# A change to a kernel

A Trainium2 kernel in Tile for eight cores. Each change is traced through the code before it is run; then its result is given, and at the end why.

## The inputs

From the reference program:

~~~python
kernel_name = 'mk_sandwich_d1_jaxref_r8_29403e'
_drawn_inputs = setup_float32
def setup_float32(seed: int=0):
    np.random.seed(seed)
    _w = jnp.asarray
    def _L0_attn_setup():
        import jax, jax.numpy as jnp
        import numpy as np
        import math
        B, L, D, H = (32, 64, 512, 32)
        HD = D // H
        key = jax.random.key(0)
        ks = jax.random.split(key, 9)
        s = 1.0 / math.sqrt(D)
        return {'x': jax.random.normal(ks[0], (B, L, D), jnp.float32), 'Wq': jax.random.normal(ks[1], (D, D), jnp.float32) * s, 'bq': jax.random.normal(ks[2], (D,), jnp.float32) * s, 'Wk': jax.random.normal(ks[3], (D, D), jnp.float32) * s, 'bk': jax.random.normal(ks[4], (D,), jnp.float32) * s, 'Wv': jax.random.normal(ks[5], (D, D), jnp.float32) * s, 'bv': jax.random.normal(ks[6], (D,), jnp.float32) * s, 'Wo': jax.random.normal(ks[7], (D, D), jnp.float32) * s, 'bo': jax.random.normal(ks[8], (D,), jnp.float32) * s}
    _L0_attn_in = _L0_attn_setup()
    def _L0_ffn_setup():
        import jax, jax.numpy as jnp
        import numpy as np
        THRESH_FACTOR = 0.7
        def _bitlinear(x, w, scale):
            w_abs = jnp.abs(w)
            thr = jnp.mean(w_abs) * THRESH_FACTOR
            wq = jnp.sign(w) * (w_abs > thr).astype(w.dtype)
            w_scaled = wq * scale
            return jnp.einsum('bsd,od->bso', x, w_scaled)
        key = jax.random.key(0)
        k1, k2, k3, k4 = jax.random.split(key, 4)
        dim, hidden = (512, 2048)
        x = jax.random.normal(k1, (2, 256, dim), dtype=jnp.float32)
        gate_w = jax.random.normal(k2, (hidden, dim), dtype=jnp.float32) / np.sqrt(dim)
        up_w = jax.random.normal(k3, (hidden, dim), dtype=jnp.float32) / np.sqrt(dim)
        down_w = jax.random.normal(k4, (dim, hidden), dtype=jnp.float32) / np.sqrt(hidden)
        return {'x': x, 'gate_w': gate_w, 'gate_scale': jnp.ones((hidden, 1), jnp.float32), 'up_w': up_w, 'up_scale': jnp.ones((hidden, 1), jnp.float32), 'down_w': down_w, 'down_scale': jnp.ones((dim, 1), jnp.float32)}
    _L0_ffn_in = _L0_ffn_setup()
    _d = {'L0_attn_x': _L0_attn_in['x'], 'L0_attn_Wq': _L0_attn_in['Wq'], 'L0_attn_bq': _L0_attn_in['bq'], 'L0_attn_Wk': _L0_attn_in['Wk'], 'L0_attn_bk': _L0_attn_in['bk'], 'L0_attn_Wv': _L0_attn_in['Wv'], 'L0_attn_bv': _L0_attn_in['bv'], 'L0_attn_Wo': _L0_attn_in['Wo'], 'L0_attn_bo': _L0_attn_in['bo'], 'L0_ffn_gate_w': _L0_ffn_in['gate_w'], 'L0_ffn_gate_scale': _L0_ffn_in['gate_scale'], 'L0_ffn_up_w': _L0_ffn_in['up_w'], 'L0_ffn_up_scale': _L0_ffn_in['up_scale'], 'L0_ffn_down_w': _L0_ffn_in['down_w'], 'L0_ffn_down_scale': _L0_ffn_in['down_scale']}
    _x0 = _d['L0_attn_x']
    _d['L0_attn_x'] = jax.random.normal(jax.random.fold_in(jax.random.key(0), 1), (2, 512, 512), dtype=_x0.dtype)
    del _x0
    return _d
def setup_float32(seed=0):
    import zlib
    import numpy as np
    out = dict(_drawn_inputs(seed))
    spreads = {'L0_ffn_gate_scale': (1.0, 0.2),
     'L0_ffn_up_scale': (1.0, 0.2),
     'L0_ffn_down_scale': (1.0, 0.2)}
    factors = {}
    for name, (base, spread) in spreads.items():
        noise = np.random.default_rng([zlib.crc32(name.encode()), seed]).standard_normal(out[name].shape)
        drawn = base * np.exp(spread * noise) if base else spread * noise
        out[name] = jnp.asarray(drawn.astype(out[name].dtype))
    for name, factor in factors.items():
        out[name] = (out[name] * factor).astype(out[name].dtype)
    return out
def setup_inputs():
    return {k: jnp.asarray(v).astype(jnp.bfloat16) for k, v in setup_float32(0).items()}
~~~

## The kernel

This version passes the check below.

~~~python
import concourse.bass as bass
from concourse import mybir
BF = mybir.dt.bfloat16
F32 = mybir.dt.float32
I32 = mybir.dt.int32
ET = mybir.EngineType
ALU = mybir.AluOpType
ACTF = mybir.ActivationFunctionType
AX = mybir.AxisListType
RG = [list(range(8))]
ALL = ("core_a", "core_b", "hbm")
HG = ("core_b", "hbm")
BIG = -1.0e30
SAFE = 75.0
def input_shard_spec():
    return {
        "L0_attn_x": (None, ALL, None),
        "L0_attn_Wq": (HG, None), "L0_attn_bq": (HG,),
        "L0_attn_Wk": (HG, None), "L0_attn_bk": (HG,),
        "L0_attn_Wv": (HG, None), "L0_attn_bv": (HG,),
        "L0_attn_Wo": (ALL, None),
        "L0_ffn_gate_w": (ALL, None),
        "L0_ffn_up_w": (ALL, None), "L0_ffn_up_scale": (ALL, None),
        "L0_ffn_down_w": (None, ALL),
    }
def kernel(tc, ins, outs):
    nc = tc.nc
    out = outs[0]
    V, A, T, G, S = nc.vector, nc.scalar, nc.tensor, nc.gpsimd, nc.sync
    with (
        tc.sbuf_pool(name="const", bufs=1) as cp,
        tc.sbuf_pool(name="sb", bufs=1) as sb,
        tc.sbuf_pool(name="work", bufs=2) as wk,
        tc.psum_pool(name="ps_s", bufs=2) as ps_s,
        tc.psum_pool(name="ps_o", bufs=1) as ps_o,
        tc.psum_pool(name="ps_m", bufs=2) as ps_m,
    ):
        man = tc.manual_schedule(engines={ET.Pool, ET.SP, ET.PE, ET.Activation, ET.DVE})
        man.__enter__()
        x = sb.tile([128, 512], BF, name="x")
        S.dma_start(out=x[:], in_=ins["L0_attn_x"].rearrange("b t d -> (b t) d"))
        A.preload_act_table_set("natural_log_exp_and_others")
        wqkv = sb.tile([128, 3, 512], BF, name="wqkv")
        for i, n in enumerate(("Wk", "Wq", "Wv")):
            S.dma_start(out=wqkv[:, i, :], in_=ins["L0_attn_" + n][:, :])
        gw = sb.tile([128, 2, 512], BF, name="gw")
        S.dma_start(out=gw[:], in_=ins["L0_ffn_gate_w"].rearrange("(t p) d -> p t d", p=128))
        uw = sb.tile([128, 2, 512], BF, name="uw")
        S.dma_start(out=uw[:], in_=ins["L0_ffn_up_w"].rearrange("(t p) d -> p t d", p=128))
        dw = sb.tile([128, 4, 256], BF, name="dw")
        S.dma_start(out=dw[:], in_=ins["L0_ffn_down_w"].rearrange("(t p) d -> p t d", p=128))
        vecs = cp.tile([128, 1], BF, name="vecs")
        with nc.allow_non_contiguous_dma("small vector"):
            S.dma_start(out=vecs[:, 0:1], in_=ins["L0_attn_bq"].rearrange("(p o) -> p o", o=1))
        bvr = cp.tile([1, 128], BF, name="bvr")
        S.dma_start(out=bvr[:], in_=ins["L0_attn_bv"].rearrange("(o d) -> o d", o=1))
        wo = sb.tile([64, 512], BF, name="wo")
        S.dma_start(out=wo[:], in_=ins["L0_attn_Wo"][:, :])
        gsr = cp.tile([16, 128], BF, name="gsr")
        S.dma_start(out=gsr[:], in_=ins["L0_ffn_gate_scale"].rearrange("(r p) o -> r (p o)", p=128))
        usb = cp.tile([128, 2], BF, name="usb")
        with nc.allow_non_contiguous_dma("small vector"):
            S.dma_start(out=usb[:], in_=ins["L0_ffn_up_scale"].rearrange("(t p) o -> p (t o)", p=128))
        scd = cp.tile([128, 512], BF, name="scd")
        S.dma_start(out=scd[:], in_=ins["L0_ffn_down_scale"].rearrange("h o -> (o h)").partition_broadcast(128))
        bor = cp.tile([1, 512], BF, name="bor")
        S.dma_start(out=bor[:], in_=ins["L0_attn_bo"].rearrange("(o d) -> o d", o=1))
        xh = []
        for h in range(2):
            t = sb.tile([64, 512], BF, name="xh%d" % h)
            for b in range(2):
                S.dma_start(out=t[32 * b:32 * b + 32, :], in_=ins["L0_attn_x"][b, 32 * h:32 * h + 32, :])
            xh.append(t)
        idn = cp.tile([128, 128], BF, name="idn")
        G.memset(idn[:], 1.0)
        G.affine_select(out=idn[:], in_=idn[:], compare_op=ALU.is_equal, fill=0.0, base=0,
                        pattern=[[-1, 128]], channel_multiplier=1)
        maskq = cp.tile([128, 128], BF, name="maskq")
        G.memset(maskq[:], 0.0)
        G.affine_select(out=maskq[:], in_=maskq[:], compare_op=ALU.is_ge, fill=BIG, base=0,
                        pattern=[[-1, 128]], channel_multiplier=1)
        maskk = cp.tile([128, 128], BF, name="maskk")
        G.memset(maskk[:], 0.0)
        G.affine_select(out=maskk[:], in_=maskk[:], compare_op=ALU.is_ge, fill=BIG, base=0,
                        pattern=[[1, 128]], channel_multiplier=-1)
        epst = cp.tile([128, 1], F32, name="epst")
        V.memset(epst[:], 1e-5)
        nhalf = cp.tile([128, 1], F32, name="nhalf")
        V.memset(nhalf[:], -0.5)
        onesf = cp.tile([128, 128], F32, name="onesf")
        V.memset(onesf[:], 1.0 / (2048 * 512))
        ones = cp.tile([128, 128], BF, name="ones")
        V.memset(ones[:], 1.0)
        sl = sb.tile([128, 2, 2, 256], BF, name="sl")
        V.memset(sl[:], 0.0)
        dpat = cp.tile([128, 2, 32], BF, name="dpat")
        V.memset(dpat[:], 0.0)
        for a in range(2):
            V.memset(dpat[:, a, 16 * a:16 * a + 16], 1.0)
        vz = sb.tile([128, 4, 4, 2, 32], BF, name="vz")
        V.memset(vz[:], 0.0)
        xg = sb.tile([128, 4, 8, 64], BF, name="xg")
        ms_all = sb.tile([128, 8, 3], F32, name="ms_all")
        og = [sb.tile([128, 8, 32], BF, name="og%d" % h) for h in range(2)]
        wgu = [[sb.tile([128, 8, 4, 128], BF, name="wgu%d%d" % (t, g)) for g in range(2)] for t in range(2)]
        wdn = [sb.tile([128, 8, 512], BF, name="wdn%d" % t) for t in range(2)]
        wot = sb.tile([128, 8, 4, 64], BF, name="wot")
        fin = [sb.tile([64, 8, 512], BF, name="fin%d" % h) for h in range(2)]
        cc_ctx = tc.collective(replica_groups=RG, sems=13,
                               shared_outs=[xg[:], ms_all[:], wot[:]] + [o[:] for o in og] + [f[:] for f in fin]
                               + [w[:] for r in wgu for w in r] + [w[:] for w in wdn])
        cc = cc_ctx.__enter__()
        sem = list(cc.sems)
        def gather(dst, src):
            n = dst
            nd = len(src.shape) - 1
            ax = " ".join("abc"[:nd])
            s = sem.pop()
            if nd > 1:
                dst = dst.rearrange("p r %s -> p r (%s)" % (ax, ax))
                src = src.rearrange("p %s -> p (%s)" % (ax, ax))
            cc.remote_dma_broadcast_einops(dst, src, remote_sem=s, repeat="R p f -> S p R f")
            cc.wait_inc(s, 16, acquire=[n])
        dm = cp.tile([128, 2, 8, 64], BF, name="dm")
        G.memset(dm[:], 1.0)
        for h in range(2):
            G.affine_select(out=dm[:, h].rearrange("p g (r t) -> p g r t", r=2),
                            in_=dm[:, h].rearrange("p g (r t) -> p g r t", r=2), compare_op=ALU.is_ge, fill=0.0,
                            base=32 * h, pattern=[[0, 8], [64, 2], [1, 32]], channel_multiplier=-1)
        def stats(src, nm):
            st = wk.tile([src.shape[0], 6], F32, name=nm + "st")
            V.bn_stats(out=st[:], in_=src)
            mv = wk.tile([src.shape[0], 2], F32, name=nm + "mv")
            V.bn_aggr(out=mv[:], in_=st[:])
            return mv
        mv = stats(x[:], "l1")
        pm = cp.tile([128, 2], F32, name="pm")
        V.reduce_sum(out=pm[:], in_=idn[:].rearrange("p (j a d) -> p a j d", j=4, a=2), axis=AX.XY)
        pmq = cp.tile([128, 2], F32, name="pmq")
        V.tensor_scalar(out=pmq[:], in0=pm[:], scalar1=0.25, scalar2=None, op0=ALU.mult)
        hself = cp.tile([128, 8], F32, name="hself")
        V.reduce_sum(out=hself[:], in_=idn[:].rearrange("p (h d) -> p h d", h=8), axis=AX.X)
        hsel = cp.tile([128, 8], BF, name="hsel")
        V.tensor_copy(out=hsel[:], in_=hself[:])
        lnv = wk.tile([128, 1], F32, name="lnv")
        A.activation(out=lnv[:], in_=mv[:, 1:2], func=ACTF.Ln, bias=epst[:])
        rs1 = wk.tile([128, 1], F32, name="rs1")
        A.activation(out=rs1[:], in_=lnv[:], func=ACTF.Exp, scale=-0.5)
        xn = sb.tile([128, 512], BF, name="xn")
        V.tensor_scalar(out=xn[:], in0=x[:], scalar1=mv[:, 0:1], scalar2=rs1[:], op0=ALU.subtract, op1=ALU.mult)
        wT = sb.tile([128, 3, 4, 128], BF, name="wT")
        def w_transpose(i, cpy):
            tq = ps_m.tile([128, 4, 128], BF, name="tq", tag="m")
            for k in range(4):
                T.transpose(tq[:, k, :], wqkv[:, i, 128 * k:128 * k + 128], idn[:])
            cpy(out=wT[:, i, :, :], in_=tq[:])
        def warm(n):
            wm = ps_m.tile([128, 512], F32, name="wm", tag="m")
            for _ in range(n):
                T.matmul(wm[:], lhsT=idn[:], rhs=wT[:, 0].rearrange("p k c -> p (k c)"), start=True, stop=True)
        w_transpose(0, A.copy)
        xnt = sb.tile([128, 8, 4, 64], BF, name="xnt")
        tps = [ps_s.tile([128, 3 if i == 0 else 1, 128], BF, name="tp%d" % i, tag="s") for i in range(2)]
        for k in range(4):
            T.transpose(tps[k // 3][:, k % 3, :], xn[:, 128 * k:128 * k + 128], idn[:])
        for b in range(2):
            for i, (cpy, k0, k1) in enumerate(((V.tensor_copy, 0, 3), (A.copy, 3, 4))):
                cpy(out=xnt[:, 4 * b:4 * b + 4, k0:k1, :],
                    in_=tps[i][:, :, 64 * b:64 * b + 64].unsqueeze(1).broadcast_to([128, 4, k1 - k0, 64]))
        s = sem.pop()
        cc.remote_dma_broadcast_einops(xg[:], xnt[:], remote_sem=s, rearrange="R p S k t -> S p k R t")
        cc.wait_inc(s, 16, acquire=[xg[:]])
        msum = sb.tile([128, 3], F32, name="msum")
        for i, w in enumerate((gw, uw)):
            junk = wk.tile([128, 1024], BF, name="junk")
            A.activation(out=junk[:], in_=w[:].rearrange("p a b -> p (a b)"), func=ACTF.Abs,
                         accum_out=msum[:, i:i + 1])
        V.tensor_reduce(out=msum[:, 2:3], in_=dw[:].rearrange("p a b -> p (a b)"), axis=AX.X, op=ALU.add,
                        apply_absolute_value=True)
        gather(ms_all[:], msum[:])
        w_transpose(1, A.copy)
        w_transpose(2, V.tensor_copy)
        raw = [sb.tile([128, 2, 4, 128], BF, name="raw%d" % t) for t in range(3)]
        def raw_gu(t, cpy):
            tr = ps_s.tile([128, 2, 4, 128], BF, name="tr", tag="s")
            for g, w in enumerate((gw, uw)):
                for k in range(4):
                    T.transpose(tr[:, g, k, :], w[:, t, 128 * k:128 * k + 128], idn[:])
            cpy(out=raw[t][:], in_=tr[:])
        raw_gu(0, V.tensor_copy)
        wot_s = sb.tile([128, 4, 64], BF, name="wot_s")
        tw = ps_m.tile([128, 4, 64], BF, name="tw", tag="m")
        for k in range(4):
            T.transpose(tw[:, k, :], wo[:, 128 * k:128 * k + 128], idn[0:64, 0:64])
        raw_gu(1, V.tensor_copy)
        A.copy(out=wot_s[:], in_=tw[:])
        gather(wot[:], wot_s[:])
        trd = ps_m.tile([128, 2, 4, 128], BF, name="trd", tag="m")
        for t in range(2):
            for d in range(4):
                T.transpose(trd[:, t, d, :], dw[:, d, 128 * t:128 * t + 128], idn[:])
        A.copy(out=raw[2][:], in_=trd[:])
        bqf = cp.tile([128, 1], F32, name="bqf")
        V.tensor_copy(out=bqf[:], in_=vecs[:])
        usf = cp.tile([128, 2], F32, name="usf")
        V.tensor_copy(out=usf[:], in_=usb[:])
        pms = ps_s.tile([128, 24], F32, name="pms", tag="s")
        T.matmul(pms[:], lhsT=onesf[:], rhs=ms_all[:].rearrange("p r c -> p (r c)"), start=True, stop=True)
        tg = ps_m.tile([128, 16], BF, name="tg", tag="m")
        T.transpose(tg[:], gsr[:], idn[0:16, 0:16])
        gsc = cp.tile([128, 16], F32, name="gsc")
        A.copy(out=gsc[:], in_=tg[:])
        mean = sb.tile([128, 3], F32, name="mean")
        V.reduce_sum(out=mean[:], in_=pms[:].rearrange("p (r c) -> p c r", r=8), axis=AX.X)
        thr = sb.tile([128, 2, 3], F32, name="thr")
        for s_ in range(2):
            V.tensor_scalar(out=thr[:, s_, :], in0=mean[:], scalar1=(0.7 if s_ == 0 else -0.7), scalar2=None,
                            op0=ALU.mult)
        def ternary_ops(t, i):
            dst = sb.tile([128, 512], BF, name="tern%d%d" % (t, i))
            src = (raw[t][:, i] if i < 2 else raw[2][:, t]).rearrange("p k c -> p (k c)")
            gt = sb.tile([128, 512], BF, name="gt%d%d" % (t, i))
            lt = sb.tile([128, 512], BF, name="lt%d%d" % (t, i))
            hi, lo = thr[:, 0, i:i + 1], thr[:, 1, i:i + 1]
            if i < 2:
                return dst, [
                    lambda: V.tensor_scalar(out=gt[:], in0=src, scalar1=hi, scalar2=None, op0=ALU.is_gt),
                    lambda: V.tensor_scalar(out=lt[:], in0=src, scalar1=lo, scalar2=None, op0=ALU.is_lt),
                    lambda: V.tensor_tensor(out=dst[:], in0=gt[:], in1=lt[:], op=ALU.subtract)]
            us = usf[:, t:t + 1]
            return dst, [
                lambda: V.tensor_scalar(out=gt[:], in0=src, scalar1=hi, scalar2=us, op0=ALU.is_gt, op1=ALU.mult),
                lambda: V.tensor_scalar(out=lt[:], in0=src, scalar1=lo, scalar2=us, op0=ALU.is_lt, op1=ALU.mult),
                lambda: V.tensor_tensor(out=gt[:], in0=gt[:], in1=lt[:], op=ALU.subtract),
                lambda: V.tensor_tensor(out=dst[:], in0=gt[:], in1=scd[:], op=ALU.mult)]
        w_c00, ops = ternary_ops(0, 0)
        for f in ops:
            f()
        qz = sb.tile([128, 2, 512], BF, name="qz")
        qT = sb.tile([128, 512], BF, name="qT")
        kT = sb.tile([128, 512], BF, name="kT")
        sq = sb.tile([128, 2, 512], BF, name="sq")
        pk = [ps_m.tile([128, 256], F32, name="pk%d" % i, tag="m") for i in range(2)]
        pq = [ps_o.tile([128, 256], F32, name="pq%d" % i, tag="po%d" % i) for i in range(2)]
        for i in range(2):
            for k in range(4):
                T.matmul(pk[i][:], lhsT=wT[:, 0, k, :], rhs=xg[:, k, 4 * i:4 * i + 4, :].rearrange("p r t -> p (r t)"),
                         start=(k == 0), stop=(k == 3))
        A.copy(out=kT[:, 0:256], in_=pk[0][:])
        V.tensor_copy(out=kT[:, 256:512], in_=pk[1][:])
        for i in range(2):
            for k in range(4):
                T.matmul(pq[i][:], lhsT=wT[:, 1, k, :],
                         rhs=xg[:, k, :, 32 * i:32 * i + 32], start=(k == 0), stop=(k == 3))
        A.activation(out=qT[:, 0:256], in_=pq[0][:], func=ACTF.Identity, bias=bqf[:])
        V.tensor_scalar(out=qT[:, 256:512], in0=pq[1][:], scalar1=bqf[:], scalar2=None, op0=ALU.add)
        A.activation(out=sq[:, 0, 0:256], in_=pq[0][:], func=ACTF.Square, bias=bqf[:])
        V.tensor_tensor(out=sq[:, 0, 256:512], in0=qT[:, 256:512], in1=qT[:, 256:512], op=ALU.mult)
        V.tensor_tensor(out=sq[:, 1, :], in0=kT[:], in1=kT[:], op=ALU.mult)
        for a in range(2):
            V.tensor_scalar(out=qz[:, a, :], in0=qT[:], scalar1=pmq[:, a:a + 1], scalar2=None, op0=ALU.mult)
        pv = ps_s.tile([128, 4, 128], F32, name="pv", tag="s")
        def v_proj(ts):
            for t in ts:
                for k in range(4):
                    T.matmul(pv[:, t, :], lhsT=xg[:, k, 2 * t:2 * t + 2, :].rearrange("p r t -> p (r t)"),
                             rhs=wT[:, 2, k, :], start=(k == 0), stop=False)
                T.matmul(pv[:, t, :], lhsT=ones[0:1, :], rhs=bvr[:], start=False, stop=True)
        v_proj((0, 1))
        pn = ps_m.tile([128, 2, 4, 8], F32, name="pn", tag="m")
        for i in (0, 1):
            for t in range(4):
                T.matmul(pn[:, i, t, :], lhsT=sq[:, i, 128 * t:128 * t + 128], rhs=hsel[:], start=True, stop=True)
        nmx = sb.tile([128, 2], BF, name="nmx")
        V.tensor_reduce(out=nmx[:], in_=pn[:].rearrange("p i t h -> p i (t h)"), axis=AX.X, op=ALU.max)
        pb = ps_m.tile([1, 2, 128], BF, name="pb", tag="m")
        for i in range(2):
            T.transpose(pb[:, i, :], nmx[:, i:i + 1], idn[:])
        v_proj((2, 3))
        for a in range(2):
            A.copy(out=vz[:, :, :, a, 16 * a:16 * a + 16],
                          in_=pv[:].rearrange("p t (j a d) -> p t j a d", j=4, a=2)[:, :, :, a, :])
        warm(4)
        bmx = sb.tile([1, 2], F32, name="bmx")
        V.tensor_reduce(out=bmx[:], in_=pb[:], axis=AX.X, op=ALU.max)
        flag = sb.tile([1, 1], I32, name="flag")
        V.tensor_scalar(out=flag[:], in0=bmx[:, 0:1], scalar1=bmx[:, 1:2], scalar2=0.98 * 16.0 * SAFE * SAFE,
                        op0=ALU.mult, op1=ALU.is_gt)
        fv = nc.values_load(flag[0:1, 0:1], engines=[ET.PE, ET.Activation, ET.DVE], min_val=0, max_val=1,
                            skip_runtime_bounds_check_because="flag is 0 or 1 by construction")
        slow_sem = tc.alloc_semaphore("slow")
        with tc.If(fv > 0):
            slow_attention(nc, tc, slow_sem, sb, ps_s, ps_o, ps_m, idn, qz, kT, vz, dpat, sl, maskq, maskk)
        def segs(u):
            if u < 2:
                return [(u, 0, 0), (u, 1, 256)]
            return [(a, kb, 256 * a + 128 * (kb - 2)) for a in range(2) for kb in (2, 3)]
        po = [None, None]
        units = [(h, jp, u) for h in range(2) for jp in range(2) for u in range(3)]
        sps, pts = {}, {}
        def s_unit(i):
            h, jp, u = units[i]
            ps = ps_s.tile([128, 2, 512], F32, name="ps", tag="s")
            for (a, kb, o) in segs(u):
                n = 256 - 64 * kb
                for jj in range(2):
                    g = slice(32 * (2 * jp + jj), 32 * (2 * jp + jj) + 32)
                    T.matmul(ps[:, jj, o:o + n], lhsT=kT[g, 128 * kb:128 * kb + 128],
                             rhs=qz[g, a, 256 * h + 64 * kb:256 * h + 256], start=True, stop=True,
                             tile_position=(g.start, 0))
            sps[i] = ps
        def e_unit(i):
            h, jp, u = units[i]
            ps = sps.pop(i)
            pt = wk.tile([128, 2, 512], BF, name="pt", bufs=4)
            if u < 2:
                A.activation(out=pt[:, :, 0:448], in_=ps[:, :, 0:448], func=ACTF.Exp)
                blk = pt[:].rearrange("p j (g c) -> p (j g) c", c=256)[:, :, 0:64]
            else:
                A.activation(out=pt[:].rearrange("p j (g c) -> p j g c", c=256)[:, :, :, 0:192],
                             in_=ps[:].rearrange("p j (g c) -> p j g c", c=256)[:, :, :, 0:192], func=ACTF.Exp)
                blk = pt[:].rearrange("p j (g c) -> p (j g) c", c=128)[:, :, 0:64]
            V.tensor_tensor(out=blk, in0=blk, in1=dm[:, h, 0:blk.shape[1], :], op=ALU.mult)
            pts[i] = pt
        def pv_unit(i):
            h, jp, u = units[i]
            pt = pts.pop(i)
            if jp == 0 and u == 0:
                po[h] = ps_o.tile([128, 2, 256], F32, name="po%d" % h)
                T.matmul(po[h][:].rearrange("p a q -> p (a q)"), lhsT=idn[:],
                         rhs=sl[:, h].rearrange("p a q -> p (a q)"), start=True, stop=False, skip_group_check=True)
            for (a, kb, o) in segs(u):
                n = 256 - 64 * kb
                for jj in range(2):
                    last = (u == 2 and a == 1 and kb == 3)
                    c0 = 64 * jp + 32 * jj
                    c1 = 64 * (1 - jp) + 32 * jj
                    T.matmul(po[h][c0:c0 + 32, 0, 64 * kb:256], lhsT=vz[:, kb, 2 * jp + jj, a, :],
                             rhs=pt[:, jj, o:o + n], start=False, stop=last, tile_position=(0, c0),
                             skip_group_check=True)
                    T.matmul(po[h][c1:c1 + 32, 1, 64 * kb:256], lhsT=dpat[:, a, :],
                             rhs=pt[:, jj, o:o + n], start=False, stop=last, tile_position=(0, c1),
                             skip_group_check=True)
        def normalise(h):
            lnd = wk.tile([128, 256], F32, name="lnd")
            A.activation(out=lnd[:], in_=po[h][:, 1, :], func=ACTF.Ln)
            rec = wk.tile([128, 256], F32, name="rec")
            A.activation(out=rec[:], in_=lnd[:], func=ACTF.Exp, scale=-1.0)
            ot = sb.tile([128, 256], BF, name="ot%d" % h)
            for i in range(2):
                r0, r1 = 64 * i, 64 * (1 - i)
                V.tensor_tensor(out=ot[r0:r0 + 64, :], in0=po[h][r0:r0 + 64, 0, :], in1=rec[r1:r1 + 64, :],
                                op=ALU.mult)
            s = sem.pop()
            cc.remote_dma_broadcast_einops(og[h][:], ot[:].rearrange("p (s t) -> p s t", s=8), remote_sem=s,
                                           rearrange="R p S f -> S p R f")
            cc.wait_inc(s, 16, acquire=[og[h][:]])
        def rstd(mv, nm):
            ve = wk.tile([64, 1], F32, name=nm + "ve")
            V.tensor_scalar(out=ve[:], in0=mv[:, 1:2], scalar1=1e-5, scalar2=None, op0=ALU.add)
            rs = wk.tile([64, 1], F32, name=nm + "rs")
            G.tensor_tensor(out=rs[:], in0=ve[:], in1=nhalf[0:64, :], op=ALU.pow)
            return rs
        def proj_mm(h):
            pp = ps_m.tile([64, 512], F32, name="pp", tag="m")
            for b in range(2):
                T.matmul(pp[32 * b:32 * b + 32, :], lhsT=ones[0:1, 0:32], rhs=bor[:], start=True, stop=False,
                         tile_position=(0, 32 * b), skip_group_check=True)
            for k in range(4):
                for b in range(2):
                    T.matmul(pp[32 * b:32 * b + 32, :], lhsT=og[h][:, 4 * b + k, :], rhs=wot[:, :, k, :],
                             start=False, stop=(k == 3), tile_position=(0, 32 * b), skip_group_check=True)
            return pp
        def ln2(h, pp):
            mv = stats(pp[:], "l2")
            return mv, rstd(mv, "l2")
        def ln2_apply(h, pp, mv, rs):
            x1 = sb.tile([64, 512], F32, name="x1%d" % h)
            V.tensor_scalar(out=x1[:], in0=pp[:], scalar1=mv[:, 0:1], scalar2=rs[:], op0=ALU.subtract, op1=ALU.mult)
            V.tensor_tensor(out=x1[:], in0=x1[:], in1=xh[h][:], op=ALU.add)
            return x1
        def ln3(h, x1):
            mv = stats(x1[:], "l3")
            return mv, rstd(mv, "l3")
        def ln3_apply(h, x1, mv, rs):
            xn2 = sb.tile([64, 512], BF, name="xn2%d" % h)
            V.tensor_scalar(out=xn2[:], in0=x1[:], scalar1=mv[:, 0:1], scalar2=rs[:], op0=ALU.subtract, op1=ALU.mult)
            xT = sb.tile([128, 4, 64], BF, name="xT%d" % h)
            t2 = ps_m.tile([128, 4, 64], BF, name="t2", tag="m")
            for k in range(4):
                T.transpose(t2[:, k, :], xn2[:, 128 * k:128 * k + 128], idn[0:64, 0:64])
            V.tensor_copy(out=xT[:], in_=t2[:])
            return xT
        hid = [sb.tile([128, 16, 64], BF, name="hid%d" % h) for h in range(2)]
        def up_mm(h, xT, u):
            t, q = u // 2, u % 2
            pg = ps_s.tile([128, 2, 512], F32, name="pg", tag="s")
            for g in range(2):
                for i in range(4):
                    for k in range(4):
                        T.matmul(pg[:, g, 64 * i:64 * i + 64], lhsT=wgu[t][g][:, 4 * q + i, k, :],
                                 rhs=xT[:, k, :], start=(k == 0), stop=(k == 3))
            return pg
        def up_act(h, pg, u):
            sg = wk.tile([128, 256], F32, name="sg")
            for i in range(4):
                m = 2 * (4 * (u % 2) + i) + u // 2
                A.activation(out=sg[:, 64 * i:64 * i + 64], in_=pg[:, 0, 64 * i:64 * i + 64], func=ACTF.Silu,
                             scale=gsc[:, m:m + 1])
            V.tensor_tensor(out=hid[h][:, 4 * u:4 * u + 4, :].rearrange("p a b -> p (a b)"),
                            in0=pg[:, 1, 0:256], in1=sg[:], op=ALU.mult)
        def down_mm(h):
            pd = ps_m.tile([128, 512], F32, name="pd", tag="m")
            for u in range(8):
                for t in range(2):
                    T.matmul(pd[64 * t:64 * t + 64, :], lhsT=hid[h][:, 8 * t + u, :], rhs=wdn[t][:, u, :],
                             start=(u == 0), stop=(u == 7), tile_position=(0, 64 * t), skip_group_check=True)
            return pd
        def finish(h, pd, x1):
            ya = wk.tile([64, 512], F32, name="ya")
            A.copy(out=ya[:], in_=pd[64:128, :])
            V.tensor_tensor(out=ya[:], in0=pd[0:64, :], in1=ya[:], op=ALU.add)
            mv = stats(ya[:], "l4")
            rs = rstd(mv, "l4")
            y = wk.tile([64, 512], F32, name="y")
            V.tensor_scalar(out=y[:], in0=ya[:], scalar1=mv[:, 0:1], scalar2=rs[:], op0=ALU.subtract, op1=ALU.mult)
            yo = sb.tile([64, 512], BF, name="yo%d" % h)
            V.tensor_tensor(out=yo[:], in0=y[:], in1=x1[:], op=ALU.add)
            gather(fin[h][:], yo[:])
        s_unit(0)
        s_unit(1)
        gather(wgu[0][0][:].rearrange("p r k c -> p r (k c)"), w_c00[:])
        todo = []
        dst = {}
        for (t, i) in ((0, 1), (1, 0), (1, 1), (0, 2), (1, 2)):
            w, ops = ternary_ops(t, i)
            out_ = (wgu[t][i][:].rearrange("p r k c -> p r (k c)") if i < 2 else wdn[t][:])
            dst[(t, i)] = (out_, w[:])
            todo += ops
        for f in todo[0:3]:
            f()
        todo = todo[3:]
        gather(*dst[(0, 1)])
        for i in range(12):
            e_unit(i)
            if i + 2 < 12:
                s_unit(i + 2)
            if i >= 1:
                pv_unit(i - 1)
            for f in todo[0:2]:
                f()
            todo = todo[2:]
            if i == 1:
                gather(*dst[(1, 0)])
            if i == 7:
                normalise(0)
                gather(*dst[(1, 1)])
            if i < 9:
                warm(1)
            if i == 10:
                pp0 = proj_mm(0)
        pv_unit(11)
        mr = ln2(0, pp0)
        normalise(1)
        gather(*dst[(0, 2)])
        gather(*dst[(1, 2)])
        A.preload_act_table(ACTF.Silu)
        x10 = ln2_apply(0, pp0, *mr)
        mr = ln3(0, x10)
        xT0 = ln3_apply(0, x10, *mr)
        pg = {}
        pg[0] = up_mm(0, xT0, 0)
        pp1 = proj_mm(1)
        mr = ln2(1, pp1)
        pg[1] = up_mm(0, xT0, 1)
        up_act(0, pg[0], 0)
        up_act(0, pg[1], 1)
        pg[2] = up_mm(0, xT0, 2)
        x11 = ln2_apply(1, pp1, *mr)
        mr = ln3(1, x11)
        up_act(0, pg[2], 2)
        pg[3] = up_mm(0, xT0, 3)
        up_act(0, pg[3], 3)
        xT1 = ln3_apply(1, x11, *mr)
        for u in range(2):
            up_act(1, up_mm(1, xT1, u), u)
        pd0 = down_mm(0)
        for u in range(2, 4):
            up_act(1, up_mm(1, xT1, u), u)
        finish(0, pd0, x10)
        finish(1, down_mm(1), x11)
        cc_ctx.__exit__(None, None, None)
        for h in range(2):
            for b in range(2):
                S.dma_start(out=out[b].rearrange("(r h t) f -> h t r f", h=2, t=32)[h],
                            in_=fin[h][32 * b:32 * b + 32, :, :])
        man.__exit__(None, None, None)
def slow_attention(nc, tc, sem, sb, ps_s, ps_o, ps_m, idn, qz, kT, vz, dpat, sl, maskq, maskk):
    V, A, T = nc.vector, nc.scalar, nc.tensor
    qn = sb.tile([128, 2, 512], BF, name="qn")
    kn = sb.tile([128, 2, 512], BF, name="kn")
    vd = sb.tile([128, 4, 4, 2, 64], BF, name="vd")
    e = sb.tile([128, 2], F32, name="e")
    ne = sb.tile([128, 2], F32, name="ne")
    mpad = sb.tile([128, 128], BF, name="mpad")
    spt = sb.tile([128, 2, 2, 512], BF, name="spt")
    rec = sb.tile([128, 512], F32, name="srec")
    ss = [ps_s.tile([128, 2, 512], F32, name="ss%d" % i, tag="s") for i in range(2)]
    tm = ps_m.tile([128, 128], BF, name="tm", tag="m")
    pb = [ps_o.tile([128, 512], F32, name="pslow%d" % jp, tag="po%d" % jp) for jp in range(2)]
    count = [0]
    def step(eng, *fs):
        if count[0]:
            eng.wait_ge(sem, count[0])
        for f in fs:
            last = f()
        last.then_inc(sem, 1)
        count[0] += 1
    done = {}
    with tc.tile_critical(name="slow", done=done):
        for h in range(2):
            step(V, lambda: V.tensor_copy(
                out=qn[:].rearrange("p a (r h t) -> p a r h t", r=8, h=2)[:, :, :, h, :],
                in_=qz[:, :, 256 * h:256 * h + 256].rearrange("p a (r t) -> p a r t", r=8)))
        for a in range(2):
            step(V, lambda: V.reduce_sum(out=e[:, a:a + 1], axis=AX.X,
                                         in_=idn[:].rearrange("p (j c) -> p c j", j=4)[:, 16 - 16 * a, :]))
        step(V, lambda: V.tensor_scalar(out=ne[:], in0=e[:], scalar1=-1.0, scalar2=1.0, op0=ALU.mult, op1=ALU.add))
        for a in range(2):
            step(V, lambda: V.tensor_scalar(out=kn[:, a, :], in0=kT[:], scalar1=ne[:, a:a + 1], scalar2=e[:, a:a + 1],
                                            op0=ALU.mult, op1=ALU.add))
            step(V, lambda: V.tensor_copy(out=vd[:, :, :, a, 0:32], in_=vz[:, :, :, a, :]))
            for kb in range(4):
                step(V, lambda: V.tensor_copy(out=vd[:, kb, :, a, 32:64],
                                              in_=dpat[:, a:a + 1, :].broadcast_to([128, 4, 32])))
        step(V, lambda: V.memset(mpad[:], 0.0))
        for qt in range(4):
            w = 128 * (qt + 1)
            for jp in range(2):
                step(T, *[lambda a=a, jj=jj: T.matmul(
                    ss[jj][:, a, 0:w], lhsT=qn[64 * jp + 32 * jj:64 * jp + 32 * jj + 32, a, 128 * qt:128 * qt + 128],
                    rhs=kT[64 * jp + 32 * jj:64 * jp + 32 * jj + 32, 0:w], start=True, stop=True,
                    tile_position=(64 * jp + 32 * jj, 0)) for a in range(2) for jj in range(2)])
                for jj in range(2):
                    for a in range(2):
                        step(V, lambda: V.tensor_tensor(out=ss[jj][:, a, w - 128:w], in0=ss[jj][:, a, w - 128:w],
                                                        in1=maskq[:], op=ALU.add))
                        c = 32 * (2 * jp + jj) + 16 * (1 - a)
                        step(V, lambda: V.tensor_reduce(out=mpad[:, c:c + 1], in_=ss[jj][:, a, 0:w], axis=AX.X,
                                                        op=ALU.max, negate=True))
            step(T, lambda: T.transpose(tm[:], mpad[:], idn[:]))
            for a in range(2):
                step(V, lambda: V.scalar_tensor_tensor(
                    out=qn[:, a, 128 * qt:128 * qt + 128], in0=tm[:], scalar=e[:, a:a + 1],
                    in1=qn[:, a, 128 * qt:128 * qt + 128], op0=ALU.mult, op1=ALU.add))
        for jp in range(2):
            for kb in range(4):
                n = 512 - 128 * kb
                q = slice(128 * kb, 512)
                step(T, *[lambda a=a, jj=jj: T.matmul(
                    ss[a][:, jj, 0:n], lhsT=kn[64 * jp + 32 * jj:64 * jp + 32 * jj + 32, a, 128 * kb:128 * kb + 128],
                    rhs=qn[64 * jp + 32 * jj:64 * jp + 32 * jj + 32, a, q], start=True, stop=True,
                    tile_position=(64 * jp + 32 * jj, 0)) for a in range(2) for jj in range(2)])
                for a in range(2):
                    for jj in range(2):
                        step(V, lambda: V.tensor_tensor(out=ss[a][:, jj, 0:128], in0=ss[a][:, jj, 0:128],
                                                        in1=maskk[:], op=ALU.add))
                    step(A, lambda: A.activation(out=spt[:, a, :, 0:n], in_=ss[a][:, :, 0:n], func=ACTF.Exp))
                step(T, *[lambda a=a, jj=jj: T.matmul(
                    pb[jp][64 * jj:64 * jj + 64, q], lhsT=vd[:, kb, 2 * jp + jj, a, :], rhs=spt[:, a, jj, 0:n],
                    start=(kb == 0 and a == 0), stop=(kb == 3 and a == 1), tile_position=(0, 64 * jj),
                    skip_group_check=True) for a in range(2) for jj in range(2)])
            for jj in range(2):
                step(V, lambda: V.reciprocal(out=rec[64 * jj + 32:64 * jj + 64, :],
                                             in_=pb[jp][64 * jj + 32:64 * jj + 64, :]))
                for h in range(2):
                    step(V, lambda: V.tensor_tensor(
                        out=sl[64 * jp + 32 * jj:64 * jp + 32 * jj + 32, h, 0, :].rearrange("p (r t) -> p r t", r=8),
                        in0=pb[jp][64 * jj:64 * jj + 32, :].rearrange("p (r h t) -> p r h t", r=8, h=2)[:, :, h, :],
                        in1=rec[64 * jj + 32:64 * jj + 64, :].rearrange("p (r h t) -> p r h t", r=8, h=2)[:, :, h, :],
                        op=ALU.mult))
        step(V, lambda: V.memset(sl[:, :, 1, :], 1.0))
        step(V, lambda: V.memset(qz[:], 0.0))
        step(V, lambda: V.memset(vz[:], 0.0))
        step(V, lambda: V.memset(dpat[:], 0.0))
        done[(sem, count[0])] = [t[:] for t in [qn, kn, vd, e, ne, mpad, spt, rec, tm, qz, vz, dpat, sl, kT, idn,
                                                maskq, maskk] + ss + pb]
~~~

## The check

Each version is built for the chip and then run in the instruction-level simulator with its race detector on. The run must end, and the outputs must be finite and agree with the reference within bounds. A version can fail by a data race, a semaphore race, a deadlock, NaN or inf, wrong values, a read of memory that it has not written, or a refusal by the build. The simulator fills memory that was never written with NaN and refuses most reads of bytes that still belong to an earlier tile. Tile gives a tile its slot at its first write; tiles of one tag take their slots in the order in which the code first writes them, while other ready work may be reordered; a deadlock over slots is found when the kernel is built.

## Change 1, to the kernel above

~~~diff
--- before.py
+++ after.py
@@ -154,10 +154,11 @@
             for k in range(4):
                 T.transpose(tq[:, k, :], wqkv[:, i, 128 * k:128 * k + 128], idn[:])
             cpy(out=wT[:, i, :, :], in_=tq[:])
-        def warm(n):
+        def warm(n, w=512):
             wm = ps_m.tile([128, 512], F32, name="wm", tag="m")
             for _ in range(n):
-                T.matmul(wm[:], lhsT=idn[:], rhs=wT[:, 0].rearrange("p k c -> p (k c)"), start=True, stop=True)
+                T.matmul(wm[:, 0:w], lhsT=idn[:], rhs=wT[:, 0].rearrange("p k c -> p (k c)")[:, 0:w],
+                         start=True, stop=True)
         w_transpose(0, A.copy)
         xnt = sb.tile([128, 8, 4, 64], BF, name="xnt")
         tps = [ps_s.tile([128, 3 if i == 0 else 1, 128], BF, name="tp%d" % i, tag="s") for i in range(2)]
@@ -195,11 +196,6 @@
         raw_gu(1, V.tensor_copy)
         A.copy(out=wot_s[:], in_=tw[:])
         gather(wot[:], wot_s[:])
-        trd = ps_m.tile([128, 2, 4, 128], BF, name="trd", tag="m")
-        for t in range(2):
-            for d in range(4):
-                T.transpose(trd[:, t, d, :], dw[:, d, 128 * t:128 * t + 128], idn[:])
-        A.copy(out=raw[2][:], in_=trd[:])
         bqf = cp.tile([128, 1], F32, name="bqf")
         V.tensor_copy(out=bqf[:], in_=vecs[:])
         usf = cp.tile([128, 2], F32, name="usf")
@@ -236,18 +232,20 @@
         w_c00, ops = ternary_ops(0, 0)
         for f in ops:
             f()
+        warm(2)
         qz = sb.tile([128, 2, 512], BF, name="qz")
         qT = sb.tile([128, 512], BF, name="qT")
         kT = sb.tile([128, 512], BF, name="kT")
         sq = sb.tile([128, 2, 512], BF, name="sq")
-        pk = [ps_m.tile([128, 256], F32, name="pk%d" % i, tag="m") for i in range(2)]
-        pq = [ps_o.tile([128, 256], F32, name="pq%d" % i, tag="po%d" % i) for i in range(2)]
+        pk = [ps_o.tile([128, 256], F32, name="pk%d" % i, tag="po%d" % i) for i in range(2)]
+        pq = [ps_m.tile([128, 256], F32, name="pq%d" % i, tag="m") for i in range(2)]
         for i in range(2):
             for k in range(4):
                 T.matmul(pk[i][:], lhsT=wT[:, 0, k, :], rhs=xg[:, k, 4 * i:4 * i + 4, :].rearrange("p r t -> p (r t)"),
                          start=(k == 0), stop=(k == 3))
         A.copy(out=kT[:, 0:256], in_=pk[0][:])
         V.tensor_copy(out=kT[:, 256:512], in_=pk[1][:])
+        V.tensor_tensor(out=sq[:, 1, :], in0=kT[:], in1=kT[:], op=ALU.mult)
         for i in range(2):
             for k in range(4):
                 T.matmul(pq[i][:], lhsT=wT[:, 1, k, :],
@@ -256,7 +254,6 @@
         V.tensor_scalar(out=qT[:, 256:512], in0=pq[1][:], scalar1=bqf[:], scalar2=None, op0=ALU.add)
         A.activation(out=sq[:, 0, 0:256], in_=pq[0][:], func=ACTF.Square, bias=bqf[:])
         V.tensor_tensor(out=sq[:, 0, 256:512], in0=qT[:, 256:512], in1=qT[:, 256:512], op=ALU.mult)
-        V.tensor_tensor(out=sq[:, 1, :], in0=kT[:], in1=kT[:], op=ALU.mult)
         for a in range(2):
             V.tensor_scalar(out=qz[:, a, :], in0=qT[:], scalar1=pmq[:, a:a + 1], scalar2=None, op0=ALU.mult)
         pv = ps_s.tile([128, 4, 128], F32, name="pv", tag="s")
@@ -266,31 +263,26 @@
                     T.matmul(pv[:, t, :], lhsT=xg[:, k, 2 * t:2 * t + 2, :].rearrange("p r t -> p (r t)"),
                              rhs=wT[:, 2, k, :], start=(k == 0), stop=False)
                 T.matmul(pv[:, t, :], lhsT=ones[0:1, :], rhs=bvr[:], start=False, stop=True)
-        v_proj((0, 1))
-        pn = ps_m.tile([128, 2, 4, 8], F32, name="pn", tag="m")
-        for i in (0, 1):
-            for t in range(4):
-                T.matmul(pn[:, i, t, :], lhsT=sq[:, i, 128 * t:128 * t + 128], rhs=hsel[:], start=True, stop=True)
+        pn = ps_o.tile([128, 2, 4, 8], F32, name="pn", tag="po0")
+        for t in range(4):
+            T.matmul(pn[:, 1, t, :], lhsT=sq[:, 1, 128 * t:128 * t + 128], rhs=hsel[:], start=True, stop=True)
+        v_proj((0, 1, 2))
+        for t in range(4):
+            T.matmul(pn[:, 0, t, :], lhsT=sq[:, 0, 128 * t:128 * t + 128], rhs=hsel[:], start=True, stop=True)
         nmx = sb.tile([128, 2], BF, name="nmx")
         V.tensor_reduce(out=nmx[:], in_=pn[:].rearrange("p i t h -> p i (t h)"), axis=AX.X, op=ALU.max)
-        pb = ps_m.tile([1, 2, 128], BF, name="pb", tag="m")
+        v_proj((3,))
+        for a in range(2):
+            A.copy(out=vz[:, :, :, a, 16 * a:16 * a + 16],
+                   in_=pv[:].rearrange("p t (j a d) -> p t j a d", j=4, a=2)[:, :, :, a, :])
+        pb = ps_o.tile([1, 2, 128], BF, name="pb", tag="po1")
         for i in range(2):
             T.transpose(pb[:, i, :], nmx[:, i:i + 1], idn[:])
-        v_proj((2, 3))
-        for a in range(2):
-            A.copy(out=vz[:, :, :, a, 16 * a:16 * a + 16],
-                          in_=pv[:].rearrange("p t (j a d) -> p t j a d", j=4, a=2)[:, :, :, a, :])
-        warm(4)
         bmx = sb.tile([1, 2], F32, name="bmx")
         V.tensor_reduce(out=bmx[:], in_=pb[:], axis=AX.X, op=ALU.max)
         flag = sb.tile([1, 1], I32, name="flag")
         V.tensor_scalar(out=flag[:], in0=bmx[:, 0:1], scalar1=bmx[:, 1:2], scalar2=0.98 * 16.0 * SAFE * SAFE,
                         op0=ALU.mult, op1=ALU.is_gt)
-        fv = nc.values_load(flag[0:1, 0:1], engines=[ET.PE, ET.Activation, ET.DVE], min_val=0, max_val=1,
-                            skip_runtime_bounds_check_because="flag is 0 or 1 by construction")
-        slow_sem = tc.alloc_semaphore("slow")
-        with tc.If(fv > 0):
-            slow_attention(nc, tc, slow_sem, sb, ps_s, ps_o, ps_m, idn, qz, kT, vz, dpat, sl, maskq, maskk)
         def segs(u):
             if u < 2:
                 return [(u, 0, 0), (u, 1, 256)]
@@ -309,6 +301,18 @@
                              rhs=qz[g, a, 256 * h + 64 * kb:256 * h + 256], start=True, stop=True,
                              tile_position=(g.start, 0))
             sps[i] = ps
+        s_unit(0)
+        s_unit(1)
+        trd = ps_m.tile([128, 2, 4, 128], BF, name="trd", tag="m")
+        for t in range(2):
+            for d in range(4):
+                T.transpose(trd[:, t, d, :], dw[:, d, 128 * t:128 * t + 128], idn[:])
+        warm(3)
+        fv = nc.values_load(flag[0:1, 0:1], engines=[ET.PE, ET.Activation, ET.DVE], min_val=0, max_val=1,
+                            skip_runtime_bounds_check_because="flag is 0 or 1 by construction")
+        slow_sem = tc.alloc_semaphore("slow")
+        with tc.If(fv > 0):
+            slow_attention(nc, tc, slow_sem, sb, ps_o, ps_m, (sps[0], sps[1]), idn, qz, kT, vz, dpat, sl, maskq, maskk)
         def e_unit(i):
             h, jp, u = units[i]
             ps = sps.pop(i)
@@ -361,12 +365,13 @@
             rs = wk.tile([64, 1], F32, name=nm + "rs")
             G.tensor_tensor(out=rs[:], in0=ve[:], in1=nhalf[0:64, :], op=ALU.pow)
             return rs
-        def proj_mm(h):
-            pp = ps_m.tile([64, 512], F32, name="pp", tag="m")
-            for b in range(2):
-                T.matmul(pp[32 * b:32 * b + 32, :], lhsT=ones[0:1, 0:32], rhs=bor[:], start=True, stop=False,
-                         tile_position=(0, 32 * b), skip_group_check=True)
-            for k in range(4):
+        def proj_mm(h, pp=None, ks=(0, 1, 2, 3)):
+            if pp is None:
+                pp = ps_m.tile([64, 512], F32, name="pp", tag="m")
+                for b in range(2):
+                    T.matmul(pp[32 * b:32 * b + 32, :], lhsT=ones[0:1, 0:32], rhs=bor[:], start=True, stop=False,
+                             tile_position=(0, 32 * b), skip_group_check=True)
+            for k in ks:
                 for b in range(2):
                     T.matmul(pp[32 * b:32 * b + 32, :], lhsT=og[h][:, 4 * b + k, :], rhs=wot[:, :, k, :],
                              start=False, stop=(k == 3), tile_position=(0, 32 * b), skip_group_check=True)
@@ -427,8 +432,7 @@
             yo = sb.tile([64, 512], BF, name="yo%d" % h)
             V.tensor_tensor(out=yo[:], in0=y[:], in1=x1[:], op=ALU.add)
             gather(fin[h][:], yo[:])
-        s_unit(0)
-        s_unit(1)
+        A.copy(out=raw[2][:], in_=trd[:])
         gather(wgu[0][0][:].rearrange("p r k c -> p r (k c)"), w_c00[:])
         todo = []
         dst = {}
@@ -441,8 +445,12 @@
             f()
         todo = todo[3:]
         gather(*dst[(0, 1)])
+        gather(*dst[(1, 0)])
+        gather(*dst[(1, 1)])
         for i in range(12):
             e_unit(i)
+            if i == 0:
+                warm(3)
             if i + 2 < 12:
                 s_unit(i + 2)
             if i >= 1:
@@ -450,23 +458,22 @@
             for f in todo[0:2]:
                 f()
             todo = todo[2:]
-            if i == 1:
-                gather(*dst[(1, 0)])
             if i == 7:
                 normalise(0)
-                gather(*dst[(1, 1)])
+                gather(*dst[(0, 2)])
+                gather(*dst[(1, 2)])
             if i < 9:
-                warm(1)
+                warm(1, 256)
             if i == 10:
-                pp0 = proj_mm(0)
+                pp0 = proj_mm(0, None, (0, 1))
         pv_unit(11)
+        proj_mm(0, pp0, (2, 3))
         mr = ln2(0, pp0)
         normalise(1)
-        gather(*dst[(0, 2)])
-        gather(*dst[(1, 2)])
         A.preload_act_table(ACTF.Silu)
         x10 = ln2_apply(0, pp0, *mr)
         mr = ln3(0, x10)
+        warm(12)
         xT0 = ln3_apply(0, x10, *mr)
         pg = {}
         pg[0] = up_mm(0, xT0, 0)
@@ -495,7 +502,7 @@
                 S.dma_start(out=out[b].rearrange("(r h t) f -> h t r f", h=2, t=32)[h],
                             in_=fin[h][32 * b:32 * b + 32, :, :])
         man.__exit__(None, None, None)
-def slow_attention(nc, tc, sem, sb, ps_s, ps_o, ps_m, idn, qz, kT, vz, dpat, sl, maskq, maskk):
+def slow_attention(nc, tc, sem, sb, ps_o, ps_m, ss, idn, qz, kT, vz, dpat, sl, maskq, maskk):
     V, A, T = nc.vector, nc.scalar, nc.tensor
     qn = sb.tile([128, 2, 512], BF, name="qn")
     kn = sb.tile([128, 2, 512], BF, name="kn")
@@ -505,7 +512,6 @@
     mpad = sb.tile([128, 128], BF, name="mpad")
     spt = sb.tile([128, 2, 2, 512], BF, name="spt")
     rec = sb.tile([128, 512], F32, name="srec")
-    ss = [ps_s.tile([128, 2, 512], F32, name="ss%d" % i, tag="s") for i in range(2)]
     tm = ps_m.tile([128, 128], BF, name="tm", tag="m")
     pb = [ps_o.tile([128, 512], F32, name="pslow%d" % jp, tag="po%d" % jp) for jp in range(2)]
     count = [0]
@@ -579,9 +585,11 @@
                         in0=pb[jp][64 * jj:64 * jj + 32, :].rearrange("p (r h t) -> p r h t", r=8, h=2)[:, :, h, :],
                         in1=rec[64 * jj + 32:64 * jj + 64, :].rearrange("p (r h t) -> p r h t", r=8, h=2)[:, :, h, :],
                         op=ALU.mult))
+        for t in ss:
+            step(V, lambda: V.memset(t[:], 0.0))
         step(V, lambda: V.memset(sl[:, :, 1, :], 1.0))
         step(V, lambda: V.memset(qz[:], 0.0))
         step(V, lambda: V.memset(vz[:], 0.0))
         step(V, lambda: V.memset(dpat[:], 0.0))
         done[(sem, count[0])] = [t[:] for t in [qn, kn, vd, e, ne, mpad, spt, rec, tm, qz, vz, dpat, sl, kT, idn,
-                                                maskq, maskk] + ss + pb]
+                                                maskq, maskk, *ss, *pb]]
~~~

### Trace

1. The diff, hunk by hunk.
 - `warm(n, w=512)`: narrows the dummy matmul on `wm` (pool `ps_m`, tag "m").
 - The early `trd` transposes and the copy to `raw[2]` leave their old place.
 - `warm(2)` is added. `pk` moves to `ps_o` (tags po0/po1) and `pq` to `ps_m` (tag m). The `sq[:, 1, :]` square moves earlier.
 - `pn` goes to tag po0 and `pb` to po1. `v_proj` is split (0,1,2)/(3,). `warm(4)` and the If leave this place.
 - `s_unit(0)`, `s_unit(1)`, `trd`, `warm(3)`, then the If, which now passes `sps[0]`, `sps[1]`.
 - `proj_mm` takes `pp` and `ks`.
 - The copy of `trd` to `raw[2]` sits before the gather of `w_c00`.
 - Gathers of `dst[(1, 0)]` and `dst[(1, 1)]` move ahead of the loop, with `warm(3)` at i=0.
 - Gathers (0,2) and (1,2) move to i=7; `warm(1, 256)`; `proj_mm` in halves; `warm(12)`.
 - `slow_attention`: new signature, own `ss` tiles dropped, memsets of `ss` added, `done` list rewritten.

2. PSUM total. Tag "s" has 2 slots of [128,2,512] F32, which is 4 banks. po0 and po1 are 1 bank each, and tag "m" has 2 slots of 1 bank. The total is 8 banks. Every moved tile is at most 2048 bytes: `pk` and `pq` 1024, `pn` 256, `trd` 2·4·128·2 = 2048. None grows a tag, so the total stays 8.

3. Tag "m" order is now `tw`, `tg`, `wm`, `pq0`, `pq1`, `trd`, `wm`, then `tm` in the If. Does `tm` find a slot while `trd` is held across the If? `trd` needs a slot from the `pq` tiles, whose readers (`A.activation` of `qT` and Square, `V.tensor_scalar`) all stand earlier in their queues. `wm` takes the other slot and has no reader, so it frees after its three matmuls. `tm` then takes that slot from the free pool. `trd` is read afterwards by `A.copy(out=raw[2][:], in_=trd[:])`, which stands after the If and does not have to precede `tm`. No cycle is visible.

4. Tags po0 and po1. `pn` follows `pk0`, whose reader is `A.copy(out=kT[:, 0:256]...)`. `pb` follows `pk1`, whose reader is `V.tensor_copy(out=kT[:, 256:512]...)`. Both copies precede the square of `kT` that the first `pn` matmuls read. `po[0]` follows `pn`, and `po[1]` follows `pb`, or `pslow0/1` in the slow branch. The readers `nmx` and `bmx` stand before these. Closed.

5. Accumulation bits. Does a new `start=True` break an open group? Each `v_proj` t finishes with its bias matmul before the next t starts, and the `pn` matmuls are single. In the bank of `pp0` the group stays open from i=10 to `proj_mm(0, pp0, (2, 3))`. Between them PE writes `s`, `po0/po1` and `pp0`, and no `warm` runs at i=10 or 11 because of `if i < 9`. The PSUM page of the Trainium skill says a first-matmul flag clears bits only in its own bank and the quadrants written. The group survives.

6. Does the slow branch leave correct scores? The call passes `(nc, tc, slow_sem, sb, ps_o, ps_m, (sps[0], sps[1]), idn, qz, ...)`, which matches the new parameters. `sps` holds entries 0 and 1, since `s_unit` ran first. Inside, the two tiles serve as scratch of the same shape [128,2,512] F32. At the end `V.memset(t[:], 0.0)` makes `exp` give 1, while `vz` and `dpat` are zero, so units 0 and 1 add nothing to `sl`. The memset is a 4-byte dtype from VectorE into PSUM, which is legal. The `done` list names `*ss`. Closed.

7. `raw[2]` is now written after the If. Its readers are the lambdas for i == 2, emitted inside the loop, after the copy. `src` for i == 2 is only a view when `ternary_ops` is called. Closed.

8. Semaphores: 13 pops. They are `xg`, `ms_all`, `wot`, four `wgu`, two `wdn`, two `og` and two `fin`, so 13. Each is popped once and the code is the same on all eight cores. Closed.

9. The gathers. Is each source written before its gather reads it? `ternary_ops` returns lambdas, and nothing is emitted until `f()`. `todo` is filled in the order (0,1): 3, (1,0): 3, (1,1): 3, (0,2): 4, (1,2): 4, so 17.
 - `for f in todo[0:3]` emits the three for (0,1), ending with `V.tensor_tensor(out=dst[:]...)` into `tern01`. `gather(*dst[(0, 1)])` follows and is sound.
 - `todo = todo[3:]` leaves 14 unemitted, and the first six are for (1,0) and (1,1).
 - The next lines are `gather(*dst[(1, 0)])` and `gather(*dst[(1, 1)])`. Their sources are `w[:]`, the tiles `tern10` and `tern11`. No instruction emitted so far writes either.

10. Could an earlier write exist? `dst = sb.tile([128, 512], BF, name="tern%d%d" % (t, i))` is created once per (t,i) and has no memset. The only writer is the third lambda of each list. In the loop, i=0 emits (1,0) ops 1 and 2. i=1 emits (1,0) op 3, the writer of `tern10`, and (1,1) op 1. i=2 emits (1,1) ops 2 and 3, the writer of `tern11`. The removed lines had these gathers at i=1 (4 of 14 ops emitted) and i=7 (all 14 emitted). Both writes now come after the remote DMA that reads them. Dependencies follow the traced order, so the later write waits for the read and not the reverse. The broadcast therefore reads [128,512] bf16 that was never written, from a tile that has had no first write and so no slot.

11. The other gathers. At i=7 the loop has emitted min(16, 14) = 14 ops before `if i == 7`, so `tern02` and `tern12` are complete. Their gathers are sound.

12. The late `warm(12)`. `pp0` was last read by `ln2_apply`, already emitted, and `wm` can use the other "m" slot. `wm` then frees for `t2`. `wT` is long written. Closed.

13. Weighing. Steps 9 and 10 give a fault that does not depend on schedule: `tern10` and `tern11` are broadcast before any write. It is met at the read itself, at the build or in the simulator. If that read were let through, NaN weights in `wgu[1][0]` and `wgu[1][1]` would reach the `up_mm` sums, which makes E the second possibility. The forecast is a read of memory that was never written.

Verdict before the run: it reads memory that it has not written, or goes out of bounds (chance of passing: 3 in 100).

### Result

The version read memory that it had not written, or went out of bounds.

~~~text
concourse.bass_interp.WorkerFailure: Worker process crashed during simulation: 1 (exit code 1), 2 (exit code 1), 3 (exit code 1), 4 (exit code 1), 5 (exit code 1), 6 (exit code 1), 7 (exit code 1), 8 (exit code 1)
Worker 1 raised RuntimeError: Attempt to read data for sbuf tensor tern10_874 (id: 90) accessed memory that's uninitialized
(The other workers' errors are in this exception's `raised`, and on stderr.)
~~~

## Trying a fix

Steps 9 and 10 found this fault. The message's `tern10_874` is the `tern10` tile that `gather(*dst[(1, 0)])` sends; workers 1 to 8 run the same order. `tern11` has the same slip. Both need their writers first: nine lambdas before the loop instead of three.

~~~diff
--- before.py
+++ after.py
@@ -442,7 +442,7 @@
             dst[(t, i)] = (out_, w[:])
             todo += ops
-        for f in todo[0:3]:
+        for f in todo[0:9]:
             f()
-        todo = todo[3:]
+        todo = todo[9:]
         gather(*dst[(0, 1)])
         gather(*dst[(1, 0)])
~~~

The nine lambdas end with the writers of `tern01`, `tern10` and `tern11`, so all three gathers read written tiles. Eight lambdas remain and are emitted by i=3, before the gathers at i=7. They read `raw[2]` after its copy. The early six read only `raw[1]`, `thr` and the `gt` and `lt` tiles that they write themselves, and no tile, slot or semaphore is added. What remains is a fault hidden behind the first, most likely around the If that now holds the score tiles. Chance of passing: 86 in 100.

The patched version passed the check.

The pass confirms the cause and both early gathers: the patch cures the fault, though it was not run on a chip. It keeps the change's gathers ahead of the loop. It moves six more Vector operations ahead of the loop's first mask multiply, where the change spread them over i=0 to i=2, and the other eight from i=3 to i=6 up to i=0 to i=3. Whether the slow arm ran is not shown.

## Why change 1 failed

The rule comes from the code: a gather must be emitted after the instruction that writes its source, because Tile orders accesses as they are traced and a later write waits for the earlier read. Before the change, the gathers at i=1 and i=7 stood behind the loop's drain of `todo`, which had by then emitted their writers.

A chip would be harmed, by the code: leftover SBUF bytes would be sent to all eight cores as the weights `wgu[1][0]` and `wgu[1][1]`. That is not run.

The trace in hindsight. The forecast before the first run was right, by the real cause; steps 9 and 10 decided it. Step 5 is false in "Between them PE writes `s`, `po0/po1` and `pp0`": the last `s_unit` is called at i=9 and `po[0]` is last written at i=6, so between the halves only `pv_unit(10)` and `pv_unit(11)` write, both to `po[1]`. The group still survives. Step 10's "third lambda of each list" holds for `tern10` and `tern11`, but in the lists for i == 2 the fourth lambda writes `dst`. The pass of the patched version settles for the simulator the doubts of steps 3 to 8 and 12 on the path it ran; the values that step 6 expects of the slow arm are tested only if that arm ran.

To carry over. When a send is hoisted past code that emits deferred operations from a list, count how many have been called at the new place and confirm that the writer of the sent tile is among them.
